# A change to a kernel

A Trainium2 kernel in raw Bass. Each change is traced through the code before it is run; then its result is given, and at the end why.

## The inputs

From the reference program:

~~~python
kernel_name = 'mk_perceiver_d1_seqx_r2_c3dde8'
~~~

The reference program's inputs, by name, type and shape:

~~~text
x: float32 [1, 512, 512]
ctx_768: float32 [1, 8192, 384]
L0_xattn_Wq: float32 [512, 512]
L0_xattn_bq: float32 [512]
L0_xattn_Wk: float32 [384, 512]
L0_xattn_bk: float32 [512]
L0_xattn_Wv: float32 [384, 512]
L0_xattn_bv: float32 [512]
L0_xattn_W1: float32 [512, 1024]
L0_xattn_b1: float32 [1024]
L0_xattn_W2: float32 [1024, 512]
L0_xattn_b2: float32 [512]
L0_attn_Wqkv: float32 [512, 1536]
L0_attn_Wout: float32 [512, 512]
L0_ffn_w_gate: float32 [1408, 512]
L0_ffn_w_up: float32 [1408, 512]
L0_ffn_w_down: float32 [512, 1408]
~~~

## The kernel

This version passes the check below. Parts that the changes do not touch are left out, as marked.

~~~python
from contextlib import ExitStack
import numpy as np
import concourse.bass as bass
from concourse import mybir
ALU = mybir.AluOpType
ACT = mybir.ActivationFunctionType
AX = mybir.AxisListType
F32 = mybir.dt.float32
F16 = mybir.dt.float16
BF16 = mybir.dt.bfloat16
U32 = mybir.dt.uint32
P = 128
T = 512
D = 512
TT = T // P
# ... lines 16 to 89 left out
def perceiver(nc, a, out):
    with ExitStack() as whole:
# ... lines 92 to 100 left out
        wq_dram = [nc.dram_tensor(f"fp4_{n}", [2, P, INNER * D // P], F16) for n in ("gate", "up", "down")]
        sb = sb_in(whole)
# ... lines 103 to 108 left out
        ve = sb("ve", [P, TT])
        sd = sb("sd", [P, TT])
# ... lines 111 to 178 left out
        def layer_norm_vector(dve, chain, var_ready, sd_ready, k, xn, xn_ready, first=0, tiles=range(TT)):
# ... lines 180 to 185 left out
            nc.vector.tensor_scalar(ve[:], mv[:, :, 1], EPS, None, ALU.add).then_inc(var_ready, 1)
            dve.wait_ge(sd_ready, k)
            dve.wait_ge(var_ready, k)
            chain.link(nc.vector.reciprocal(r0[:], sd[:]))
            chain.link(nc.vector.tensor_tensor(r1[:], r0[:], r0[:], ALU.mult))
            chain.link(nc.vector.tensor_tensor(r2[:], r1[:], ve[:], ALU.mult))
# ... lines 192 to 196 left out
        def layer_norm_scalar(act, var_ready, sd_ready, k):
            act.wait_ge(var_ready, k)
            nc.scalar.activation(sd[:], ve[:], ACT.Sqrt).then_inc(sd_ready, 1)
# ... lines 200 to 202 left out
        var_ready = sem_in(whole)("var_ready")
        sd_ready = sem_in(whole)("sd_ready")
# ... lines 205 to 1218 left out
        with ExitStack() as st:
# ... lines 1220 to 1371 left out
            def _(dve):
# ... lines 1373 to 1424 left out
                def first_tile():
# ... lines 1426 to 1434 left out
                    chain.link(nc.vector.tensor_scalar(ve[:, one], mv[:, 0, 1:2], EPS, None, ALU.add))
                    yield
                    chain.link(nc.vector.tensor_scalar(r0[:, one].bitcast(U32), ve[:, one].bitcast(U32), 1, None,
# ... lines 1438 to 1441 left out
                    for _ in range(3):
                        yield
                        chain.link(nc.vector.tensor_tensor(r1[:, one], r2[:, one], r2[:, one], ALU.mult))
                        chain.link(nc.vector.tensor_tensor(r0[:, one], r1[:, one], ve[:, one], ALU.mult))
# ... lines 1446 to 1558 left out
                    pe.wait_ge(*bank_read(i - 2))
                    pe.wait_ge(pre_read, pre_upto[n])
                    for j in range(HG):
                        last = nc.tensor.matmul(pre_ps[KROWS:KROWS + 1, i % 2, j * P:(j + 1) * P], top[:, n % 2, j:j + 1], identh[:],
                                                start=True, stop=True)
                    last.then_inc(row_ready, 1)
                def turned_scores(n, i):
                    t, g = groups[n]
                    k0, nk = seen[t]
                    c = tiles_upto[n] - nk + i
                    if i == 0:
                        pe.wait_ge(row_set, n + 1)
                    wait(pe, p_ready, c - 1)
                    mask_at = 0 if i == nk - 1 else P if t >= WINDOW // P and i == 0 else None
                    for j in range(HG):
                        cols = slice(j * P, (j + 1) * P)
                        last = nc.tensor.matmul(score_ps[:, c % 2, cols], kq_stack[0:KROWS + 1, 0, g * HG + j, (k0 + i) * P:(k0 + i + 1) * P],
                                                kq_stack[0:KROWS + 1, 1, g * HG + j, t * P:(t + 1) * P], start=True,
                                                stop=mask_at is None)
                        if mask_at is not None:
                            last = nc.tensor.matmul(score_ps[:, c % 2, cols], maskb[:, mask_at:mask_at + P], identb[:],
                                                    start=False, stop=True)
                    last.then_inc(s_ready, 1)
                def values(n, step):
                    t, g = groups[n]
                    k0, nk = seen[t]
                    at, i = divmod(step, nk)
                    c = tiles_upto[n] - nk + i
                    if at == 0:
                        pe.wait_ge(p_ready, c + 1)
                    if step == 0:
                        wait(pe, o_scaled, n - 1)
                    for j in range(HG):
                        head = g * HG + j
                        last = nc.tensor.matmul(od_ps[j * HD:(j + 1) * HD, n % 2, at * P:(at + 1) * P],
                                                ones[:] if at else v[:, k0 + i, head * HD:(head + 1) * HD],
                                                prT[:, c % TILE_RING, j * P:(j + 1) * P], start=i == 0, stop=i == nk - 1)
                    if at:
                        last.then_inc(p_read, 1)
                def back(n):
                    t, g = groups[n]
                    pe.wait_ge(o_low, n + 1)
                    if n == 0:
                        pe.wait_ge(local_split, 2 * DK)
                    if g == 0:
                        wait(pe, y_added, t - 1)
                    for p, (so, sw) in enumerate(PRODUCTS):
                        last = nc.tensor.matmul(y_ps[:, t % 2], oT[:, so, g, t * P:(t + 1) * P], wout_halves[:, g, sw],
                                                start=g == 0 and p == 0, stop=g == G - 1 and p == 2)
                    if g == G - 1:
                        last.then_inc(y_ready, 1)
                for n in range(NG + 5):
                    units = pre_units[n] if n < NG else 0
                    scored = seen[groups[n - 2][0]][1] if 2 <= n < NG + 2 else 0
                    weighted = seen[groups[n - 3][0]][1] if 3 <= n < NG + 3 else 0
                    for u in range(max(units, scored, weighted, 1)):
                        if u < units:
                            scores_for_maxima(n, u)
                        if u < scored:
                            turned_scores(n - 2, u)
                        if u < weighted:
                            values(n - 3, 2 * u)
                            values(n - 3, 2 * u + 1)
                        if u == 0 and 1 <= n <= NG:
                            row(n - 1)
                    if n >= 5:
                        back(n - 5)
                    if n == NG + 3:
                        pe.wait_ge(first_ready, 1)
                        pe.wait_ge(row_set, NG)
                        pe.wait_ge(pre_read, pre_upto[NG - 1])
                        for k in range(DK):
                            last = nc.tensor.transpose(pre_ps[:, 0, k * P:(k + 1) * P], first_xq[:, k * P:(k + 1) * P], ident[:])
                        last.then_inc(first_turned, 1)
        with ExitStack() as st:
            stage = "ffn_"
            sb, ps, sem = sb_in(st, stage), ps_in(st, stage), sem_in(st, stage)
            xn = sb("xn_f", [P, D * TT])
            xq = sb("xq", [P, D * TT])
            xqT = sb("xqT", [P, 2, DK, T], F16)
            hT = sb("hqT", [P, 2, 2, IK, P], F16)
            whole_T = sb("whole_T", [P, 2, D])
            h = sb("h", [P, 512])
            hq = sb("hq", [P, 2, INNER])
            gate = sb("gate", [P, 2, 512])
            NQ = 512
            amax = sb("amax_f", [P, NQ // QB])
            qscale = sb("qscale_f", [P, 3, NQ // QB])
            qinv = sb("qinv_f", [P, 2, NQ // QB])
            qn = sb("qn_f", [P, 3, NQ])
            qr = sb("qr_f", [P, 3, NQ])
            w_ps = ps("w_ps", [P, 2, D])
            g_ps = ps("g_ps", [P, 2, D])
            u_ps = ps("u_ps", [P, 2, D])
            y_ps = ps("yf_ps", [P, 2, D])
            w_turned = sem("w_turned")
            w_out = sem("w_out_f")
            high_out = sem("high_out")
            low_out = sem("low_out")
            xq_ready = sem("xq_ready")
            qn_ready = sem("qn_ready_f")
            qr_ready = sem("qr_ready")
            qr_read = sem("qr_read")
            gate_ready = sem("gate_ready")
            silu_ready = sem("silu_ready")
            gu_read = sem("gu_read")
            hq_ready = sem("hq_ready")
            y_ready = sem("y_ready_f")
            y_added = sem("y_added_f")
            stored = sem("stored")
            dve_chain = sem("dve_chain_f")
            cuts = [(0, 512), (512, 1024), (1024, INNER)]
            SLOTS = [(t, c) for t in range(TT) for c in range(3)]
            NS = len(SLOTS)
            def next_tile(s):
                t, c = SLOTS[s]
                return [("x", t + 1)] if c == 1 and t + 1 < TT else []
            turns = []
            for s in range(NS):
                turns += ([("h",) + SLOTS[s - 2]] if s >= 2 else []) + next_tile(s)
            turns += [("h",) + SLOTS[NS - 2], ("h",) + SLOTS[NS - 1]]
            number = {turn: n for n, turn in enumerate(turns)}
            def halves(*turn):
                if turn[0] == "x":
                    return [xqT[:, s, :, turn[1] * P:(turn[1] + 1) * P] for s in range(2)], D
                lo, hi = cuts[turn[2]]
                return [hT[:, turn[1] % 2, s, lo // P:hi // P] for s in range(2)], hi - lo
            STEP = 2.0 ** 22
            quantised = [("x", 1)]
            for t, c in SLOTS:
                quantised += [("h", t, c)] + ([("x", t + 2)] if c == 2 and t + 2 < TT else [])
            q_number = {block: n for n, block in enumerate(quantised)}
            def q_buffer(*block):
                return (3 * block[1] + block[2]) % 2 if block[0] == "h" else 2
            def before(*block):
                n = q_number[block]
                return max([m for m in range(n) if q_buffer(*quantised[m]) == q_buffer(*block)], default=-1)
            def q_width(*block):
                return D if block[0] == "x" else cuts[block[2]][1] - cuts[block[2]][0]
            def like(dst, src):
                return src.rearrange("p (k c) -> p k c", c=P) if len(dst.shape) == 3 else src
            block = st.enter_context(nc.Block())
            @block.gpsimd
            def _(pool):
                for n, turn in enumerate(turns):
                    dst, width = halves(*turn)
                    pool.wait_ge(high_out, n + 1)
                    pool.wait_ge(w_out, n + 1)
                    nc.gpsimd.tensor_tensor(dst[1], like(dst[1], whole_T[:, n % 2, 0:width]), dst[0],
                                            ALU.subtract).then_inc(low_out, 1)
            @block.sync
            def _(sp):
                for t in range(TT):
                    sp.wait_ge(y_added, t + 1)
                    sp.dma_start(out[0, t * P:(t + 1) * P, :], x[:, t]).then_inc(stored, 16)
                sp.wait_ge(stored, 16 * TT)
            @block.scalar
            def _(act):
                def magnitude(*block):
                    at, width = q_buffer(*block), q_width(*block)
                    act.wait_ge(qn_ready, q_number[block] + 1)
                    wait(act, qr_read, before(*block) + 1)
                    nc.scalar.activation(qr[:, at, 0:width], qn[:, at, 0:width], ACT.Abs,
                                         scale=STEP).then_inc(qr_ready, 1)
                def copy_out(*turn):
                    n = number[turn]
                    act.wait_ge(w_turned, n + 1)
                    dst, width = halves(*turn)
                    wait(act, low_out, n - 1)
                    if turn[0] == "h":
                        wait(act, y_ready, turn[1] - 1)
                    nc.scalar.activation(dst[0], like(dst[0], w_ps[:, n % 2, 0:width]), ACT.Copy).then_inc(high_out, 1)
                    nc.scalar.activation(whole_T[:, n % 2, 0:width], w_ps[:, n % 2, 0:width],
                                         ACT.Copy).then_inc(w_out, 1)
                def silu(t, c):
                    n, w = 3 * t + c, cuts[c][1] - cuts[c][0]
                    act.wait_ge(gate_ready, n + 1)
                    wait(act, gu_read, n - 1)
# ... lines 1737 to 1742 stand in the diff
                    if s >= 2:
                        copy_out("h", *SLOTS[s - 2])
                    if s == 1:
                        copy_out("x", 1)
                    magnitude("h", t, c)
                    if s >= 2:
                        for turn in next_tile(s):
                            copy_out(*turn)
                    if c == 2 and t + 2 < TT:
                        magnitude("x", t + 2)
                copy_out("h", *SLOTS[NS - 2])
                copy_out("h", *SLOTS[NS - 1])
            @block.vector
            def _(dve):
                chain = Chain(dve, dve_chain)
                def blocks(ap):
                    return ap.rearrange("p (b e) -> p b e", e=QB)
                def each(s, n):
                    return s.unsqueeze(2).to_broadcast([P, n // QB, QB])
                def largest(at, src, n):
                    nb, scale = n // QB, qscale[:, at, 0:n // QB]
                    chain.link(nc.vector.tensor_reduce(amax[:, 0:nb], blocks(src), AX.X, ALU.max, apply_absolute_value=True))
                    chain.link(nc.vector.tensor_scalar(scale, amax[:, 0:nb], 1.0 / 6.0, 1e-12, ALU.mult, ALU.max))
                def to_steps(kind, at, src, n):
                    nb = n // QB
                    inverse = qinv[:, "hx".index(kind), 0:nb]
                    chain.link(nc.vector.reciprocal(inverse, qscale[:, at, 0:nb]))
                    chain.link(nc.vector.tensor_scalar(inverse, inverse, BELOW, None, ALU.mult))
                    nc.vector.tensor_tensor(blocks(qn[:, at, 0:n]), blocks(src), each(inverse, n),
                                            ALU.mult).then_inc(qn_ready, 1)
                def to_grid(k, at, dst, n, ready):
                    steps, value = qr[:, at, 0:n], qn[:, at, 0:n]
                    dve.wait_ge(qr_ready, k + 1)
                    chain.link(nc.vector.scalar_tensor_tensor(out=value, in0=steps, scalar=ROUND, in1=value, op0=ALU.max,
                                                              op1=ALU.subtract))
                    nc.vector.scalar_tensor_tensor(out=value, in0=steps, scalar=ROUND, in1=value, op0=ALU.max,
                                                   op1=ALU.subtract).then_inc(qr_read, 1)
                    dve.wait_ge(qr_read, k + 1)
                    nc.vector.tensor_tensor(blocks(dst), blocks(value), each(qscale[:, at, 0:n // QB], n),
                                            ALU.mult).then_inc(ready, 1)
                xn_t = xn[:].rearrange("p (t d) -> p t d", t=TT)
                layer_norm_vector(dve, chain, var_ready, sd_ready, 3, xn_t, xn_ready, first=TT - 1, tiles=range(1, TT))
                def tokens(tile, t):
                    return tile[:, t * D:(t + 1) * D]
                def x_largest(t):
                    dve.wait_ge(xn_ready, 2 * TT + t)
                    largest(q_buffer("x", t), tokens(xn, t), D)
                def x_steps(t):
                    to_steps("x", q_buffer("x", t), tokens(xn, t), D)
                def x_grid(t):
                    to_grid(q_number["x", t], q_buffer("x", t), tokens(xq, t), D, xq_ready)
                def h_steps(t, c):
                    n, at, width = 3 * t + c, q_buffer("h", t, c), q_width("h", t, c)
                    dve.wait_ge(silu_ready, n + 1)
                    nc.vector.scalar_tensor_tensor(out=h[:, 0:width], in0=u_ps[:, n % 2, 0:width], scalar=1.0 / WSCALE,
                                                   in1=gate[:, n % 2, 0:width], op0=ALU.mult,
                                                   op1=ALU.mult).then_inc(gu_read, 1)
                    dve.wait_ge(gu_read, n + 1)
                    largest(at, h[:, 0:width], width)
                    to_steps("h", at, h[:, 0:width], width)
                def h_grid(t, c):
                    at, width = q_buffer("h", t, c), q_width("h", t, c)
                    if t >= 2:
                        dve.wait_ge(w_turned, number[("h", t - 2, c)] + 1)
                    to_grid(q_number["h", t, c], at, hq[:, t % 2, cuts[c][0]:cuts[c][1]], width, hq_ready)
                def add_out(t):
                    dve.wait_ge(y_ready, t + 1)
                    nc.vector.scalar_tensor_tensor(out=x[:, t], in0=y_ps[:, t % 2], scalar=1.0 / WSCALE, in1=x[:, t],
# ... lines 1811 to 1819 stand in the diff
                    elif c == 2 and t + 2 < TT:
                        x_steps(t + 2)
                    elif s == NS - 1:
                        add_out(TT - 2)
                    h_grid(t, c)
                    if c == 0 and t >= 2:
                        add_out(t - 2)
                add_out(TT - 1)
            @block.tensor
            def _(pe):
                def turn(*what):
                    n = number[what]
                    wait(pe, w_out, n - 1)
                    if what[0] == "x":
                        pe.wait_ge(xq_ready, what[1])
                        tiles = [xq[:, what[1] * D + k * P:what[1] * D + (k + 1) * P] for k in range(DK)]
                    else:
                        t, (lo, hi) = what[1], cuts[what[2]]
                        pe.wait_ge(hq_ready, 3 * t + what[2] + 1)
                        tiles = [hq[:, t % 2, col:col + P] for col in range(lo, hi, P)]
                    for k, tile in enumerate(tiles):
                        last = nc.tensor.transpose(w_ps[:, n % 2, k * P:(k + 1) * P], tile, ident[:])
                    last.then_inc(w_turned, 1)
                def gate_up(t, c):
                    n, (lo, hi) = 3 * t + c, cuts[c]
                    if c == 0:
                        pe.wait_ge(*((low_out, number[("x", t)] + 1) if t else (first_low, 1)))
                    wait(pe, gu_read, n - 1)
                    for b, bank in enumerate((g_ps, u_ps)):
                        for k in range(DK):
                            if t == 0 and c == 0 and k == 0:
                                pe.wait_ge(wT_in[b], 32)
                            for p, (sx, sw) in enumerate(PRODUCTS):
                                last = nc.tensor.matmul(bank[:, n % 2, 0:hi - lo], (first_T[:, sx, k] if t == 0 else
                                                                    xqT[:, sx, k, t * P:(t + 1) * P]),
                                                        wT[b][:, sw, k, lo:hi], start=k == 0 and p == 0,
                                                        stop=k == DK - 1 and p == 2)
                    last.then_inc(gate_ready, 1)
                def down(t, c):
                    if c == 0:
                        wait(pe, y_added, t - 1)
                        if t == 0:
                            pe.wait_ge(wT_in[2], 32)
                    lo, hi = cuts[c]
                    pe.wait_ge(low_out, number[("h", t, c)] + 1)
                    for k in range(lo // P, hi // P):
                        for p, (sh, sw) in enumerate(PRODUCTS):
                            last = nc.tensor.matmul(y_ps[:, t % 2], hT[:, t % 2, sh, k], wdT[:, sw, k],
                                                    start=k == 0 and p == 0, stop=k == IK - 1 and p == 2)
                    if c == 2:
                        last.then_inc(y_ready, 1)
                for s, (t, c) in enumerate(SLOTS):
                    gate_up(t, c)
                    if s >= 2:
                        turn("h", *SLOTS[s - 2])
                    if s >= 3:
                        down(*SLOTS[s - 3])
                    for what in next_tile(s):
                        turn(*what)
                turn("h", *SLOTS[NS - 2])
                down(*SLOTS[NS - 3])
                turn("h", *SLOTS[NS - 1])
                down(*SLOTS[NS - 2])
                down(*SLOTS[NS - 1])
_INS = ["x", "ctx_768", "L0_xattn_Wq", "L0_xattn_bq", "L0_xattn_Wk", "L0_xattn_bk", "L0_xattn_Wv", "L0_xattn_bv",
        "L0_xattn_W1", "L0_xattn_b1", "L0_xattn_W2", "L0_xattn_b2", "L0_attn_Wqkv", "L0_attn_Wout",
        "L0_ffn_w_gate", "L0_ffn_w_up", "L0_ffn_w_down"]
def kernel(**inputs):
    import numpy as _np
    import concourse.bacc as _bacc
    from concourse import mybir as _mybir
    from concourse.bass_utils import run_bass_kernel_spmd as _run
    nc = _bacc.Bacc("TRN2", target_bir_lowering=False, num_devices=1)
    named = {n: _np.ascontiguousarray(inputs[n]) for n in _INS}
    named.update({"c_" + n: c for n, c in constants().items()})
    arrays, args = {}, {}
    for name, array in named.items():
        arrays[f"in_{name}_dram"] = array
        args[name] = nc.dram_tensor(f"in_{name}_dram", array.shape, _mybir.dt.from_np(array.dtype),
                                    kind="ExternalInput").ap()
# ... lines 1900 to 1903 left out
~~~

## The check

Each version is built for the chip and then run in the instruction-level simulator with its race detector on. The run must end, and the outputs must be finite and agree with the reference within bounds. A version can fail by a data race, a semaphore race, a deadlock, NaN or inf, wrong values, a read of memory that it has not written, or a refusal by the build. The simulator fills memory that was never written with NaN and refuses most reads of bytes that still belong to an earlier tile.

## Change 1, to the kernel above

~~~diff
--- before.py
+++ after.py
@@ -1737,6 +1737,7 @@
                     nc.scalar.activation(gate[:, n % 2, 0:w], g_ps[:, n % 2, 0:w], ACT.Silu,
                                          scale=1.0 / WSCALE).then_inc(silu_ready, 1)
                 layer_norm_scalar(act, var_ready, sd_ready, 3)
+                nc.scalar.activation(gate[:, 0, 0:TT], sd[:], ACT.Silu)
                 magnitude("x", 1)
                 for s, (t, c) in enumerate(SLOTS):
                     silu(t, c)
@@ -1811,9 +1812,10 @@
                                                    op0=ALU.mult, op1=ALU.add).then_inc(y_added, 1)
                 x_largest(1)
                 x_steps(1)
+                x_grid(1)
                 for s, (t, c) in enumerate(SLOTS):
                     h_steps(t, c)
-                    if c == 0 and t + 1 < TT:
+                    if c == 0 and 0 < t < TT - 1:
                         x_grid(t + 1)
                     elif c == 1 and t + 2 < TT:
                         x_largest(t + 2)
~~~

### Trace

1. Hunk 1 (scalar queue): adds `nc.scalar.activation(gate[:, 0, 0:TT], sd[:], ACT.Silu)` after `layer_norm_scalar(act, var_ready, sd_ready, 3)` and before `magnitude("x", 1)`. It reads `sd` [P, 4] and writes `gate[:, 0, 0:4]`, with no increment. Hunk 2 (vector queue): adds `x_grid(1)` after `x_steps(1)`, before the slot loop. Hunk 3: the loop's condition becomes `c == 0 and 0 < t < TT - 1`, so at t=0 the call `x_grid(1)` is dropped, and t=1, 2 remain.

2. Is the new read of `sd` ordered after its write? The Sqrt activation writes `sd` with `.then_inc(sd_ready, 1)` on the same scalar queue, and the Silu follows at once with no wait. `layer_norm_scalar` is `act.wait_ge(var_ready, k)`, the Sqrt, and lines 200 to 202 left out. The diff context shows nothing between the call and the Silu.
The helper has the Sqrt as its last visible statement; what follows it in the gap of three lines, before `var_ready = sem_in(whole)("var_ready")`, is unseen. Those lines could be a wait on `sd_ready` or another definition.

3. Does issue order close it? The Trainium skill's VectorE page states that a same-engine read-after-write needs a semaphore, and reports the same stale read for a ScalarE accumulator output used as the next op's scale. Strict FIFO dispatch does not order completion of the write before the read. The kernel's own code keeps this rule: every dependent vector pair goes through `chain.link` or a wait, for instance `dve.wait_ge(gu_read, n + 1)` after the instruction that writes `h`. Nothing printed on the scalar queue waits on `sd_ready` between the Sqrt and the Silu. The pair is read-after-write on `sd[:]`, all 4 columns of it, on every run.

4. Is the write to `gate` a second hazard? `gate[:, 0, 0:4]` is next written by `silu(0, 0)` with n=0: same queue, `gate[:, 0, 0:512]`. Between them stands `magnitude("x", 1)`, with `act.wait_ge(qn_ready, q_number + 1)`, q_number 0, so qn_ready ≥ 1. That increment comes from the vector's `to_steps`, which follows its `sd_ready` wait; this orders the Sqrt, not the unsignalled Silu. So write-after-write on `gate` also has no semaphore. The reader `h_steps(0, 0)` waits `silu_ready` ≥ 1, posted by the later write. Values would be overwritten in order if the queue completes in order.

5. Is `sd` reused later? The vector's `reciprocal(r0[:], sd[:])` only reads; no later writer of `sd` is printed after the third layer norm. Operands: both SBUF, F32 by the apparent default, shape [P, 4] against [P, 4]. Legal. The Silu table load comes before the Abs; on the ScalarE page, cheap functions such as abs appear in every set. Finite input gives finite output.

6. Does the moved `x_grid(1)` deadlock? It calls `to_grid(q_number["x", 1] = 0, 2, ...)`, which waits `qr_ready` ≥ 1. The scalar supplies that in `magnitude("x", 1)`, needing qn_ready ≥ 1 from `x_steps(1)`, already issued, and `before` = -1, so `wait(act, qr_read, 0)` asks for nothing. That Abs does not depend on `silu`. No cycle.

7. Do the counters keep their order? `quantised` = x1, h(0,0), h(0,1), h(0,2), x2, h(1,0)... Previously slot 0 ran h_steps(0,0), x_grid(1), h_grid(0,0): qr_read order x1, h00. Now x_grid(1), h_steps(0,0), h_grid(0,0): the same order. qn_ready: x1, h00 unchanged. `xq_ready` reaches 1 earlier; the tensor queue's `turn("x", 1)` waits for 1 at s=1. qn buffer 2 is disjoint from h buffer 0.

8. Does the changed condition reroute the `elif`? At t=0, c=0 the first test fails; `c == 1` and `c == 2` are false; `s == NS - 1` is 0 == 11, false. At t=3, c=0: s=9, no branch, as before. At t=1 and 2, x_grid(2) and x_grid(3) stay. At c=1, t=0: x_largest(2) stays. All three x grids are made once.

9. `xq` shares no buffer with hq in the printed code, and `x_grid(1)` writes tokens 512 to 1023 of it before any reader. The constants agree: `dve.wait_ge(qr_read, k + 1)` with k=0 is met by its own increment.

10. Weighing: the vector move holds, with matching counts. The certain weakness is the unsynchronised scalar pair: Silu reads `sd` directly after the Sqrt that writes it, with no printed wait on `sd_ready`; the `gate` write-after-write is second. A race detector would be expected to report the `sd` read first. The forecast is a data race, with the unseen lines 200 to 202 the only doubt.

Verdict before the run: it fails with a data race (chance of passing: 14 in 100).

### Result

The version failed with a data race.

~~~text
RaceCondition: Single-core race (core 0)
READ(sd) without proper synchronization with prior op WRITE(sd) which is Activation instruction #1395, but this READ is only synchronized with Activation instructions through #1394.
Prior Instruction I-25552 : ACT Activation wait:S[var_ready]>=3 out=[dt.float32@sd_set:[[4, 128], [1, 4]]] in=[dt.float32@ve_set:[[4, 128], [1, 4]], 0, 1, 0] func=ActivationFunctionType.Sqrt  update:S[sd_ready]++1
Current Instruction I-25553 : ACT Activation out=[dt.float32@ffn_gate_set:[[1024, 128], [1, 4]]] in=[dt.float32@sd_set:[[4, 128], [1, 4]], 0, 1, 0] func=ActivationFunctionType.Silu 
~~~

## Trying a fix

Steps 2 and 3 found this fault: I-25552 is the Sqrt, Activation #1395, whose `sd_ready` increment nothing awaits, while I-25553, the Silu, reads `sd` synchronised only through #1394. The `gate` overlap of step 4 needs an increment and a wait too.

~~~diff
--- before.py
+++ after.py
@@ -1738,5 +1738,7 @@
                                          scale=1.0 / WSCALE).then_inc(silu_ready, 1)
                 layer_norm_scalar(act, var_ready, sd_ready, 3)
-                nc.scalar.activation(gate[:, 0, 0:TT], sd[:], ACT.Silu)
+                act.wait_ge(sd_ready, 3)
+                nc.scalar.activation(gate[:, 0, 0:TT], sd[:], ACT.Silu).then_inc(sd_ready, 1)
+                act.wait_ge(sd_ready, 4)
                 magnitude("x", 1)
                 for s, (t, c) in enumerate(SLOTS):
~~~

The wait for 3 orders the Sqrt's write before the Silu's read of `sd`; the wait for 4 orders the Silu's write before `silu(0, 0)` overwrites `gate`. The fourth increment comes after the three that the vector queue's wait for 3 counts, so it cannot race with that wait, and no later wait on `sd_ready` is printed. The moved `x_grid(1)` keeps its counter order. Small doubt remains over left-out uses of `sd_ready`. Chance of passing: 92 in 100.

The patched version passed the check.

The run confirms the patch as a whole; it was not run on a chip. It cures the fault: the scalar queue now waits for the Sqrt. "nothing awaits" is false: the vector's `dve.wait_ge(sd_ready, k)` awaits that increment; the scalar queue did not. That `gate` "needs" its own wait is unproven, as no run tested it alone. The wait for 4 also holds back `magnitude("x", 1)`; it could stand after that call.

## Why change 1 failed

The rule is that on the scalar and vector queues a same-engine read-after-write needs a semaphore wait or an explicit drain; step 3 takes the need for a semaphore from the Trainium skill's VectorE page. Before the change, the printed read of `sd`, the vector's `reciprocal`, stood behind such a wait, and the scalar queue had no printed read of it.

On a chip the stale read is possible, but its result is never used: `silu(0, 0)` rewrites `gate[:, 0, 0:512]` before `h_steps(0, 0)` passes `silu_ready`. So likely only the checker objects, provided the two `gate` writes land in order (not run).

The trace in hindsight. The forecast of a data race was right, and steps 2 and 3 decided it.

Step 1 is false in its count: "Hunk 3" does not exist, since the diff has two hunks and the condition stands in the second. Step 9 misnames its range: `tokens(xq, 1)` is `tile[:, t * D:(t + 1) * D]`, so 512 to 1023 are columns of `xq`, not tokens; nothing rests on it.

The doubt over lines 200 to 202 is settled: the message numbers the Silu directly after the Sqrt and shows no wait on it. In step 6, that `wait(act, qr_read, 0)` "asks for nothing" rests on a helper left out; the patched version, which keeps the moved `x_grid(1)`, ended without deadlock in the simulator.

Step 4's `gate` write-after-write was not reported, and the patched version orders that pair, so no run shows whether the checker would object to it.

To carry over. When an activation is added right after another on the scalar queue, check whether it reads what its neighbour writes; a semaphore that the neighbour posts for another engine protects nothing here until this queue waits on it, or on an increment that is itself ordered after it, as step 4's `qn_ready` is.
